# A change to a kernel

A Trainium2 kernel in raw Bass. Each change is traced through the code before it is run; then its result is given, and at the end why.

## The inputs

The reference program's inputs, by name, type and shape:

~~~text
x: float32 [1250, 768]
src: int32 [40000]
dst: int32 [40000]
L0_gnn_W1: float32 [768, 1024]
L0_gnn_a_src1: float32 [4, 256]
L0_gnn_a_dst1: float32 [4, 256]
L0_gnn_b1: float32 [1024]
L0_gnn_g1: float32 [1024]
L0_gnn_be1: float32 [1024]
L0_gnn_Wr1: float32 [768, 1024]
L0_gnn_br1: float32 [1024]
L0_gnn_W2: float32 [1024, 768]
L0_gnn_a_src2: float32 [1, 768]
L0_gnn_a_dst2: float32 [1, 768]
L0_gnn_b2: float32 [768]
L0_gnn_g2: float32 [768]
L0_gnn_be2: float32 [768]
L0_gnn_Wr2: float32 [1024, 768]
L0_gnn_br2: float32 [768]
L0_ffn_W1: float32 [8, 768, 384]
L0_ffn_b1: float32 [8, 384]
L0_ffn_W2: float32 [8, 384, 768]
L0_ffn_b2: float32 [8, 768]
L0_ffn_Wr: float32 [768, 8]
L0_ffn_br: float32 [8]
~~~

## The kernel

This version passes the check below. Parts that the changes do not touch are left out, as marked.

~~~python
from contextlib import ExitStack
import numpy as np
import concourse.bass as bass
from concourse import mybir
F32 = mybir.dt.float32
BF16 = mybir.dt.bfloat16
I32 = mybir.dt.int32
U32 = mybir.dt.uint32
I16 = mybir.dt.int16
U16 = mybir.dt.uint16
ALU = mybir.AluOpType
ACT = mybir.ActivationFunctionType
AX = mybir.AxisListType.X
ds = bass.ds
N, D = 1250, 768
TP, NT = 125, 10
H, HC = 4, 256
C1 = H * HC
# ... lines 19 to 24 left out
PW, NP = 2 * WD, NW // 2
# ... lines 26 to 28 left out
W1C = C1 + 8
KD, K1 = D // 128, C1 // 128
X2 = 2 * D
# ... lines 32 to 37 stand in the diff
EPS = 1e-5
SLOPE = 0.2
MAGIC = 12582912.0
CHUNKS = [(0, 4), (4, 4), (8, 2)]
XW = HC + 1
D2 = D // 2
# ... lines 44 to 49 stand in the diff
LM2 = (4 * 512, 0)
# ... lines 51 to 56 stand in the diff
        self.eng, self.sem, self.base, self.n = eng, sem, 0, 0
    def link(self, ins):
        self.n += 1
        ins.then_inc(self.sem, 1)
        self.eng.wait_ge(self.sem, self.base + self.n)
    def enter(self, trip, per):
        self.kept = self.base + self.n
        self.per = per
        self.base, self.n = self.kept + trip * per, 0
    def leave(self, passes):
        assert self.n == self.per, (self.n, self.per)
        self.base, self.n = self.kept + passes * self.per, 0
def gnn_ffn(nc, x, src, dst, W1, a_src1, a_dst1, b1, g1, be1, Wr1, br1, W2, a_src2, a_dst2, b2, g2, be2, Wr2,
# ... lines 70 to 73 left out
    xs_d = nc.dram_tensor("xs_d", (E * CAP, XR), F32, kind="Internal").ap()
    out_t = out.rearrange("(t p) d -> t p d", p=TP)
    with ExitStack() as ctx:
        def region(name, words):
            return ctx.enter_context(nc.sbuf_tensor(name, [128, words], F32))
        def sem(name):
            return ctx.enter_context(nc.semaphore(name))
        RX = region("RX", NT * D)
        RW1 = region("RW1", KD * (W1C + C1))
        RC = region("RC", NT * N // 2)
        RW2X = region("RW2X", K1 * X2 + NT * H * XW)
        RW2 = RW2X[:, 0:K1 * X2]
        RXL = RW2X[:, K1 * X2:K1 * X2 + NT * H * XW]
        RB = region("RB", 3 * C1 + 16)
        RK = region("RK", 1276)
        def carver(reg):
            at = [0]
            def take(words, rows=128):
                v = reg[0:rows, at[0]:at[0] + words]
                at[0] += words
                assert at[0] <= reg.shape[1], (at[0], reg.shape)
                return v
            return take
        def r3(v, a):
            return v.rearrange("p (a b) -> p a b", a=a)
        k = carver(RK)
        ident = k(128)
        upper = k(TP, TP)
        identb = k(63).bitcast(BF16)[0:TP, 0:TP]
        negib = k(63).bitcast(BF16)[0:TP, 0:TP]
        ones = k(TP)
# ... lines 105 to 107 left out
        mv = k(2, TP)
        veps = k(1, TP)
        rstd = k(1, TP)
# ... lines 111 to 122 left out
        base8 = k(8, TP)
# ... lines 124 to 126 left out
        ohs = k(8, TP)
        acum = k(8, TP)
        posn = k(8, TP)
        jnk8 = k(8, TP)
        posf = k(2, TP)
        fbr_bc = k(8, TP)
        nmx = k(2, TP)
# ... lines 134 to 136 left out
        gsum = k(2, TP)
        gex = r3(k(2 * 8, TP), 2)
        lgk = r3(k(2 * 8, TP), 2)
        tok = k(NT, TP).bitcast(I32)
        wr_sb = r3(k(KD * E), KD)
# ... lines 142 to 188 left out
        s0 = NT * 2 * DW
# ... lines 190 to 199 left out
        lmt2 = RW1[0:TP, 4 * N:5 * N].bitcast(BF16).rearrange("p (s m d) -> p s m d", s=2, m=NT)
        jas2 = RW1[0:TP, 0:4 * D].rearrange("p (s m c w) -> p s m c w", s=2, m=2, c=2)
        jmax2 = r3(RW1[0:TP, 2 * N:4 * N], 2)
        c = carver(RX)
        r2row = c(2 * N, TP)
# ... lines 205 to 218 stand in the diff
        pausea = d(1, 1)
        cnt_f = d(8, 1)
        n_f = d(8, 1)
        incl = d(8, 1)
        one8 = d(8, 1)
        jump = d(8, 1)
        iota32 = d(32, 1)
        slot_f = r3(d(4 * 32, 1), 4)
        slot_i = r3(d(4 * 32, 1).bitcast(I32), 4)
# ... lines 228 to 251 stand in the diff
        ld_x0 = sem("ld_x0")
        ld_x1 = sem("ld_x1")
        ld_x = sem("ld_x")
# ... lines 255 to 337 left out
        norm2_done = sem("norm2_done")
        xr_loaded = [sem(f"xr_loaded{i}") for i in range(2)]
        x1_ready = sem("x1_ready")
        x1_stored = [sem(f"x1_stored{i}") for i in range(2)]
        xf_ready = sem("xf_ready")
        xf_turned = sem("xf_turned")
        xf_kept = sem("xf_kept")
        router_done = sem("router_done")
# ... lines 346 to 357 stand in the diff
        mm1_done = sem("mm1_done")
        h_added = sem("h_added")
        h_ready = sem("h_ready")
        h_turned = sem("h_turned")
        h_kept = sem("h_kept")
        mm2_done = sem("mm2_done")
        y_ready = sem("y_ready")
        y_stored = sem("y_stored")
        gate_arg = sem("gate_arg")
        gate_exp = sem("gate_exp")
        tg_kept = sem("tg_kept")
        gate_set = sem("gate_set")
        tok_ready = sem("tok_ready")
        y_drained = sem("y_drained")
        base_loaded = sem("base_loaded")
        bias_ready = sem("bias_ready")
        block = ctx.enter_context(nc.Block())
        def step_wait(eng, i):
            p, m = divmod(i, NT)
            if m == NT - 1:
# ... lines 378 to 383 stand in the diff
        @block.sync
        def _(sp):
            x_t = x.rearrange("(t p) d -> t p d", p=TP)
# ... lines 387 to 395 left out
            sp.dma_start(abc[:, 0, :], a_src1.rearrange("h c -> (h c)")[None, :].to_broadcast([128, C1])).then_inc(ld_a, 16)
            sp.dma_start(abc[:, 1, :], a_dst1.rearrange("h c -> (h c)")[None, :].to_broadcast([128, C1])).then_inc(ld_a, 16)
# ... lines 398 to 467 left out
            for m, w in enumerate((b2, g2)):
                sp.dma_start(bia2[:, m, :], w[None, :].to_broadcast([TP, D])).then_inc(ld_d, 16)
            def load_expert(e):
                w0 = (e % WRING) * WE
                sp.dma_start(wbuf[:, w0:w0 + KD * FI].rearrange("p (k f) -> p k f", k=KD),
# ... lines 473 to 510 stand in the diff
                sp.sem_inc(w_ready, 1)
            for i in range(2):
                sp.wait_ge(x1_stored[i], 32 * HT)
        @block.gpsimd
        def _(pool):
            own = Chain(pool, pool_own)
            g = nc.gpsimd
            own.link(g.memset(ident, 0.0))
# ... lines 519 to 558 left out
            g.memset(xl[:, :, :, HC:XW], 1.0).then_inc(ones_ready, 1)
            with pool.Fori(0, NT) as t:
                pool.wait_ge(var_ready, t + NT + 1)
                g.tensor_tensor(rstd, veps, mhalf, ALU.pow).then_inc(rstd_ready, 1)
            pool.wait_ge(tile_done, HT * PASSES)
            g.memset(xl2[:, :, 0:1, D2:DW], 1.0).then_inc(ones2_ready, 1)
            for i in range(2):
# ... lines 566 to 611 stand in the diff
                hold(0)
                put_rows()
                g.tensor_copy(tok_g, tgr_i[:, ds(at, 1)]).then_inc(tok_ready, 1)
                pool.wait_ge(tok_ready, n * 2 + 1)
                pool.wait_ge(y_stored, before)
                hold(1)
                get_rows()
                pool.wait_ge(y_stored, n * 16)
                hold(2)
                g.tensor_copy(tok_s, tgr_i[:, ds(at, 1)]).then_inc(tok_ready, 1)
            pool.wait_ge(tok_ready, total * 2)
            pool.wait_ge(y_ready, total)
# ... lines 624 to 628 left out
        def _(dve):
# ... lines 630 to 846 left out
            for t in range(NT):
# ... lines 848 to 852 left out
                v.tensor_tensor_reduce(out=jmax2[:, t % 2, :], in0=as2_bc, in1=PSA[0:TP, LM2[t % 2]:LM2[t % 2] + N], scale=1.0,
                                       scalar=3 * NEG, op0=ALU.add, op1=ALU.max,
                                       accum_out=mx[:, 0, t:t + 1]).then_inc(max2_step, 1)
# ... lines 856 to 876 left out
            def d_norm(t):
# ... lines 878 to 885 left out
                last.then_inc(norm2_done, 1)
                dve.wait_ge(norm2_done, t + 1)
                d_stats(hb2[b])
            def d_x1(t):
                b = t % 2
                own.link(v.scalar_tensor_tensor(hb2[b], hb2[b], mv[:, 0:1], bia2[:, 1, :], ALU.subtract, ALU.mult))
                dve.wait_ge(rstd_ready, 2 * NT + 2 * t + 1)
                dve.wait_ge(xr_loaded[b], 32 * (t // 2 + 1))
                v.scalar_tensor_tensor(xr[b], hb2[b], rstd, xr[b], ALU.mult, ALU.add).then_inc(x1_ready, 1)
                dve.wait_ge(x1_ready, t + 1)
                d_stats(xr[b])
# ... lines 897 to 910 stand in the diff
                own.link(v.max_index(ix8, mx8, lgk[:, b, :]))
                own.link(v.tensor_copy(ixf, ix8))
                v.tensor_scalar(oh[:, 0, :], iota8, ixf[:, 0:1], None, ALU.is_equal)
                own.link(v.tensor_scalar(oh[:, 1, :], iota8, ixf[:, 1:2], None, ALU.is_equal))
                v.tensor_tensor(ohs, oh[:, 0, :], oh[:, 1, :], ALU.add).then_inc(top_ready, 1)
                v.tensor_scalar(nmx[:, b:b + 1], mx8[:, 0:1], -1.0, None, ALU.mult).then_inc(gate_arg, 1)
# ... lines 917 to 996 stand in the diff
            def xt_keep(t):
                act.wait_ge(xt_turned, t + 1)
                s.copy(xTt[t][:, 0:4, :].rearrange("p a b -> p (a b)"), ps[6][:, 0:4 * TP]).then_inc(xt_ready, 1)
                s.copy(xTt[t][:, 4:6, :].rearrange("p a b -> p (a b)"), ps[7][:, 0:2 * TP]).then_inc(xt_ready, 1)
            def dense_keep(t, c):
                act.wait_ge(dense_done, 3 * t + c + 1)
                if c == 0:
                    last = s.copy(xl[:, t, 0:2, 0:HC], r3(ps[0][0:TP, :], 2))
                elif c == 1:
# ... lines 1006 to 1136 left out
            for c, (b0, nb) in enumerate(CHUNKS):
                act.wait_ge(asb2_done, c + 1)
                s.copy(as2_bc[:, b0 * TP:(b0 + nb) * TP], ps[c][0:TP, 0:nb * TP]).then_inc(asb2_kept, 1)
            for t in range(2, NT):
                mask2(t)
            for c in range(5):
                act.wait_ge(rrow2_done, c + 1)
                s.copy(r2row[:, c * 500:(c + 1) * 500], ps[RR2[c]][0:TP, 0:500]).then_inc(rrow2_kept, 1)
            act.wait_ge(rrow2_kept, 5)
            for m in range(NT):
                if m == NT - 1:
                    act.wait_ge(res2_done, NT)
                s.activation(p2[m], r2row[:, 0:N], ACT.Exp, bias=as2c[:, m:m + 1])
# ... lines 1150 to 1162 stand in the diff
                return act.snap((n % TR) * (1 + E), min_val=0, max_val=(TR - 1) * (1 + E))
            def xs_keep(n):
# ... lines 1165 to 1182 stand in the diff
                s.copy(gate_now, tgr[:, ds(at, 1)]).then_inc(gate_set, 1)
                act.wait_ge(gate_set, n + 1)
                s.activation(fb2g, fb2_bc[:, ds(e * D, D)], ACT.Copy, scale=gate_now).then_inc(bias_ready, 1)
            def gelu(n):
                act.wait_ge(h_added, n + 1)
                s.activation(gb, gb, ACT.Gelu).then_inc(h_ready, 1)
            def h_keep(n):
                act.wait_ge(h_turned, n + 1)
# ... lines 1191 to 1211 stand in the diff
        def _(pe):
            mm = nc.tensor.matmul
            tr = nc.tensor.transpose
            idt = ident[0:TP, 0:TP]
# ... lines 1216 to 1234 left out
            def dense(t, c):
                bank, c0, c1 = ((0, 0, 2 * HC), (1, 2 * HC, 3 * HC), (4, 3 * HC, W1C))[c]
# ... lines 1237 to 1447 left out
            def d_row(t, m):
                pe.wait_ge(prob2_ready, m + 1)
                if m == 0 and t >= 3:
                    pe.wait_ge(norm2_done, t - 2)
                for c in range(2):
                    last = mm(ps[PAIR[t % 3][c]][0:TP, 0:DW - c], p2[m][:, t * TP:(t + 1) * TP], xl2[:, m, c, 0:DW - c],
# ... lines 1454 to 1456 left out
            def d_route(t):
                pe.wait_ge(xf_ready, t + 1)
                if t == 0:
# ... lines 1460 to 1479 stand in the diff
                for t in range(2):
                    d_row(t, m)
            pe.wait_ge(ld_wr, 32)
            for t in range(2, NT):
# ... lines 1484 to 1552 stand in the diff
        "L0_ffn_br"]
def kernel(**inputs):
    import concourse.bacc as bacc
# ... lines 1556 to 1558 left out
    for name in _INS:
        a = np.ascontiguousarray(inputs[name])
        arrays[f"in_{name}"] = a
        args.append(nc.dram_tensor(f"in_{name}", a.shape, mybir.dt.from_np(a.dtype), kind="ExternalInput").ap())
    args.append(nc.dram_tensor("out_0", (N, D), F32, kind="ExternalOutput").ap())
# ... lines 1564 to 1566 left out
~~~

## The check

Each version is built for the chip and then run in the instruction-level simulator with its race detector on. The run must end, and the outputs must be finite and agree with the reference within bounds. A version can fail by a data race, a semaphore race, a deadlock, NaN or inf, wrong values, a read of memory that it has not written, or a refusal by the build. The simulator fills memory that was never written with NaN and refuses most reads of bytes that still belong to an earlier tile. The race detector takes semaphore waits and drains, with what follows from them, as order. Queue order serves between TensorE's matmuls and transposes, except in the row-tile case below; on another engine it does not order a compute instruction's write after an earlier compute instruction's read, whatever the distance. It also counts as data races, when nothing orders them, two engines on one PSUM bank and 32-partition quadrant, reads included; two matmuls from different row tiles of one tiling mode into one bank and quadrant; and two Pool instructions in which different Q7 cores both read or both write the same 16 partitions, the cores being counted from each operand's start partition. A wait on an engine's compute instruction covers its earlier compute instructions. Most reads of SBUF or PSUM bytes last written under another tensor's name are refused, padding included.

## Change 1, to the kernel above

~~~diff
--- before.py
+++ after.py
@@ -32,6 +32,7 @@
 E, FI = 8, 384
 KF = FI // 128
 CAP = 1280
+ALWAYS = (0, 2, 5)
 XR = D + 1 + E
 NONE = 1 << 20
 NEG = -1.0e30
@@ -44,6 +45,8 @@
 DW = D2 + 1
 HN = N // 2
 HT = NT // 2
+EARLY, CUT = 3, 6
+W0 = 4 * D
 PASSES = 2 * H
 EBUF = 4
 LM = (5 * 512, 2 * 512)
@@ -51,6 +54,8 @@
 RB2 = (3, 7)
 RR2 = (0, 1, 2, 4, 5)
 PAIR = ((0, 1), (2, 4), (5, 6))
+M1, M2 = (2, 1, 2), (4, 7)
+RT = (NT - 1) * (7,) + (0,)
 ROUTE = (9, 18, 26, 34, 43, 51, 60, 69, 78)
 class Chain:
     def __init__(self, eng, sem):
@@ -205,14 +210,18 @@
         p2 = [RW1[0:TP, m * N:(m + 1) * N] for m in range(NT - 1)] + [c(N, TP)]
         xr = [c(D, TP), RB[0:TP, 2 * D:3 * D]]
         xfr = [c(XR, TP), RB[0:TP, 3 * D:3 * D + XR]]
+        b0 = 3 * N + D + XR
+        xfr8 = RX[0:TP, b0 + KD * 128:b0 + KD * 128 + XR]
         as2_bc = c(N, TP)
         e2b = as2_bc
-        hb2 = [c(D, TP)]
+        hb2 = [RX[0:TP, NT * D - D:NT * D]]
         bia2 = r3(RB[0:TP, 0:2 * D], 2)
         WE = KD * FI + KF * D
         WRING = 4
-        wbuf = RW2X[:, 0:WRING * WE]
-        d = carver(RXL[:, s0:NT * H * XW])
+        wbuf = RW2X[:, W0:W0 + WRING * WE]
+        hb2.append(RXL[0:TP, s0:s0 + D])
+        xfT = r3(RXL[:, s0 + D:s0 + D + KD * TP], KD)
+        d = carver(RXL[:, s0 + D + KD * TP:NT * H * XW])
         pos_all = r3(d(NT * 2, TP).bitcast(U32), NT)
         mx8 = d(8, TP)
         pausep = d(5, 1)
@@ -228,24 +237,40 @@
         iscr2 = d(32, 1).bitcast(I32)
         past = r3(d(32 * (E - 1), 1), 32)
         hops = r3(d(32 * (E - 1), 1), 32)
-        xfT = r3(d(KD * TP), KD)
-        hb2.append(d(D, TP))
-        f = carver(RW1)
-        xs = f(XR)
-        xsT = r3(f(KD * 128), KD)
+        cut8 = d(8, 1)
+        hopm = d(8, 1)
+        iotam = d(32, 1)
+        full8 = d(8, 1)
+        inc8 = d(8, 1)
+        past3 = r3(d(EARLY * E, 1), EARLY)
+        hops3 = r3(d(EARLY * E, 1), EARLY)
+        early_f = d(2 * EARLY, 1)
+        early_i = d(2 * EARLY, 1).bitcast(I32)
+        f = carver(RW2[:, 0:W0])
+        xs = [f(XR), f(XR)]
         gb = f(FI)
         hT = r3(f(KF * 128), KF)
+        fb1e = [f(FI)]
+        f = carver(RX[:, b0:NT * D - D])
+        xsT = r3(f(KD * 128), KD)
+        fb2g = f(D)
+        f = carver(RX[:, 0:2 * N])
         ya = f(D)
         yb = f(D)
+        f(XR - D)
+        xs.append(RX[:, D:D + XR])
         base = f(D)
-        fb2g = f(D)
         TR = 4
         tgr = f(TR * (1 + E))
         tgr_i = tgr.bitcast(I32)
         gate_now = f(1)
         tok_g = f(1).bitcast(I32)
         tok_s = f(1).bitcast(I32)
+        f = carver(RW1)
         fb1_bc = f(E * FI)
+        wearly = [wbuf[:, 0:WE], wbuf[:, WE:2 * WE], f(WE)]
+        f = carver(RW1[:, (NT - 1) * N:KD * (W1C + C1)])
+        fb1e += [f(FI), f(FI)]
         fb2_bc = RC[:, 0:E * D]
         PSA = ctx.enter_context(nc.psum_tensor("PSA", [128, 8 * 512], F32))
         ps = [PSA[:, i * 512:(i + 1) * 512] for i in range(8)]
@@ -346,12 +371,16 @@
         top_ready = sem("top_ready")
         rank_done = sem("rank_done")
         pos_ready = sem("pos_ready")
-        rows_sent = sem("rows_sent")
+        rows_sent = [sem(f"rows_sent{i}") for i in range(2)]
         count_done = sem("count_done")
         slots_ready = sem("slots_ready")
         w_in = [sem(f"w_in{i}") for i in range(E)]
         w_ready = sem("w_ready")
         ld_fb = sem("ld_fb")
+        ld_fb1e = sem("ld_fb1e")
+        ld_fb2 = sem("ld_fb2")
+        early_ready = sem("early_ready")
+        we_in = [sem(f"we_in{i}") for i in range(EARLY)]
         xs_loaded = sem("xs_loaded")
         xs_turned = sem("xs_turned")
         xs_kept = sem("xs_kept")
@@ -378,6 +407,10 @@
                 eng.wait_ge(tile_done, HT * (p + 1))
             else:
                 eng.wait_ge(row_step, (NT - 1) * p + m + 1)
+        def row_of(t):
+            return xfr8 if t == NT - 2 else xfr[0] if t == NT - 1 else xfr[t % 2]
+        def xs_of(n):
+            return xs[n] if isinstance(n, int) and n < EARLY else xs[0]
         def rows(eng, o, i, s):
             eng.dma_start(o[0:112], i[0:112]).then_inc(s, 16)
             eng.dma_start(o[112:TP], i[112:TP]).then_inc(s, 16)
@@ -473,38 +506,61 @@
                              F1[e].rearrange("(k p) f -> p k f", p=128)).then_inc(w_in[e], 16)
                 sp.dma_start(wbuf[:, w0 + KD * FI:w0 + WE].rearrange("p (k f) -> p k f", k=KF),
                              F2[e].rearrange("(k p) f -> p k f", p=128)).then_inc(w_in[e], 16)
+            def load_early(i, e):
+                sp.dma_start(wearly[i][:, 0:KD * FI].rearrange("p (k f) -> p k f", k=KD),
+                             F1[ds(e, 1)].rearrange("o (k p) f -> p (o k) f", p=128)).then_inc(we_in[i], 16)
+                sp.dma_start(wearly[i][:, KD * FI:WE].rearrange("p (k f) -> p k f", k=KF),
+                             F2[ds(e, 1)].rearrange("o (k p) f -> p (o k) f", p=128)).then_inc(we_in[i], 16)
             def load_xr(t):
                 rows(sp, xr[t % 2], xr_d[t], xr_loaded[t % 2])
             for i in range(2):
                 sp.wait_ge(xr_stored[i], 32 * HT)
                 load_xr(i)
             sp.wait_ge(res2_done, NT)
-            load_expert(0)
-            load_expert(1)
             sp.wait_ge(prob2_ready, NT)
-            sp.dma_start(fb2_bc.rearrange("p (e f) -> p e f", e=E), fb2[None].to_broadcast([128, E, D])).then_inc(ld_fb, 16)
+            sp.dma_start(fb2_bc.rearrange("p (e f) -> p e f", e=E), fb2[None].to_broadcast([128, E, D])).then_inc(ld_fb2, 16)
             for t in range(NT):
+                if t == CUT + 2:
+                    sp.wait_ge(early_ready, 1)
+                    who = [sp.value_load(early_i[0:1, i:i + 1], min_val=0, max_val=E - 1) for i in range(EARLY)]
+                    first = [sp.value_load(early_i[0:1, EARLY + i:EARLY + i + 1], min_val=0, max_val=E * CAP - 128)
+                             for i in range(EARLY)]
+                    for i in range(2):
+                        sp.wait_ge(rows_sent[i], 32 * (CUT // 2))
+                    for i in range(EARLY):
+                        sp.dma_start(xs[i], xs_d[ds(first[i], 128), :]).then_inc(xs_loaded, 16)
+                    for i in range(2):
+                        load_early(i, who[i])
+                    sp.dma_start(fb1e[0], fb1[ds(who[0], 1), :].to_broadcast([128, FI])).then_inc(ld_fb1e, 16)
                 if t == NT - 1:
                     sp.wait_ge(row2_done, NT)
-                    sp.dma_start(fb1_bc.rearrange("p (e f) -> p e f", e=E),
-                                 fb1[None].to_broadcast([128, E, FI])).then_inc(ld_fb, 16)
+                    for i in range(1, EARLY):
+                        sp.dma_start(fb1e[i], fb1[ds(who[i], 1), :].to_broadcast([128, FI])).then_inc(ld_fb1e, 16)
+                    load_early(2, who[2])
                 sp.wait_ge(x1_ready, t + 1)
                 rows(sp, out_t[t], xr[t % 2], x1_stored[t % 2])
                 if t + 2 < NT:
                     sp.wait_ge(x1_stored[t % 2], 32 * (t // 2 + 1))
                     sp.wait_ge(xf_ready, t + 1)
                     load_xr(t + 2)
-            for e in range(2):
-                sp.wait_ge(w_in[e], 32)
-                sp.sem_inc(w_ready, 1)
-            sp.wait_ge(rows_sent, 32 * NT)
-            sp.dma_start(xs, xs_d[0:128, :]).then_inc(xs_loaded, 16)
+            sp.wait_ge(slots_ready, 1)
+            row = sp.value_load(slot_i[0:1, 1, EARLY:EARLY + 1], min_val=0, max_val=E * CAP - 128)
+            sp.wait_ge(mm2_done, 1)
+            load_expert(0)
+            for i in range(2):
+                sp.wait_ge(rows_sent[i], 32 * HT)
+            sp.wait_ge(xs_turned, 1)
+            sp.wait_ge(tg_kept, 1)
+            sp.dma_start(xs[0], xs_d[ds(row, 128), :]).then_inc(xs_loaded, 16)
+            sp.dma_start(fb1_bc.rearrange("p (e f) -> p e f", e=E), fb1[None].to_broadcast([128, E, FI])).then_inc(ld_fb, 16)
+            sp.wait_ge(mm2_done, 2)
+            load_expert(1)
             load_expert(2)
+            sp.wait_ge(router_done, NT)
             load_expert(3)
-            sp.wait_ge(slots_ready, 1)
-            for e in range(2, E):
+            for e in range(E):
                 if e >= WRING:
-                    used = sp.value_load(slot_i[0:1, 2, e - WRING:e - WRING + 1], min_val=0, max_val=27)
+                    used = sp.value_load(slot_i[0:1, 2, e - WRING:e - WRING + 1], min_val=0, max_val=31)
                     sp.wait_ge(mm2_done, used)
                     load_expert(e)
                 sp.wait_ge(w_in[e], 32)
@@ -566,46 +622,62 @@
                 pool.wait_ge(xr_stored[i], 32 * HT)
             own.link(g.iota(iscr2, pattern=[[1, 32]], base=0, channel_multiplier=0))
             own.link(g.tensor_copy(iota32, iscr2))
+            own.link(g.tensor_scalar(iotam, iota32, float(-EARLY), None, ALU.add))
             own.link(g.memset(one8, 1.0))
             pool.wait_ge(xs_zeroed, NT * 16)
             def scatter(t):
-                if t:
-                    pool.wait_ge(rows_sent, 32 * t)
+                pool.wait_ge(rows_sent[t % 2], 32 * (t // 2))
                 pool.wait_ge(pos_ready, t + 1)
+                if t == CUT:
+                    pool.wait_ge(xs_loaded, 16 * EARLY)
                 for m in range(2):
                     g.indirect_dma_start(out=xs_d, out_offset=bass.IndirectOffsetOnAxis(ap=pos_all[:, t, m:m + 1], axis=0),
-                                         in_=xfr[t % 2], in_offset=None).then_inc(rows_sent, 16)
+                                         in_=row_of(t), in_offset=None).then_inc(rows_sent[t % 2], 16)
+            def hold(i):
+                g.tensor_tensor(pausep[:, i:i + 1], one8[:, 0:1], one8[:, 0:1], ALU.mult)
+            def ring(n):
+                return pool.snap((n % TR) * (1 + E), min_val=0, max_val=(TR - 1) * (1 + E))
+            last_row = pool.to_reg(N - 1)
+            last_early = pool.to_reg(CUT * TP - 1)
+            def get_rows(of=out, last=last_row):
+                g.indirect_dma_start(out=base, out_offset=None, in_=of,
+                                     in_offset=bass.IndirectOffsetOnAxis(ap=tok_g, axis=0), bounds_check=last,
+                                     oob_is_err=False).then_inc(base_loaded, 16)
+            def put_rows():
+                g.indirect_dma_start(out=out, out_offset=bass.IndirectOffsetOnAxis(ap=tok_s, axis=0), in_=yb,
+                                     in_offset=None, bounds_check=last_row, oob_is_err=False).then_inc(y_stored, 16)
             for t in range(NT):
                 for m in range(2):
                     pool.wait_ge(var_ready, 2 * NT + 2 * t + m + 1)
                     g.tensor_tensor(rstd, veps, mhalf, ALU.pow).then_inc(rstd_ready, 1)
+                    if t == NT - 1 and m == 0:
+                        pool.wait_ge(tg_kept, 1)
+                        g.tensor_copy(tok_g, tgr_i[:, 0:1])
+                        g.tensor_copy(tok_s, tgr_i[:, 0:1]).then_inc(tok_ready, 2)
+                        for i in range(2):
+                            pool.wait_ge(x1_stored[i], 32 * (CUT // 2))
+                        pool.wait_ge(tok_ready, 2)
+                        get_rows(out[0:CUT * TP, :], last_early)
                 if t:
                     scatter(t - 1)
             scatter(NT - 1)
+            for n in range(1, EARLY):
+                pool.wait_ge(tg_kept, n + 1)
+                pool.wait_ge(y_ready, n)
+                put_rows()
+                at = n * (1 + E)
+                g.tensor_copy(tok_g, tgr_i[:, at:at + 1]).then_inc(tok_ready, 1)
+                pool.wait_ge(tok_ready, n * 2 + 1)
+                pool.wait_ge(y_stored, n * 16)
+                get_rows(out[0:CUT * TP, :], last_early)
+                g.tensor_copy(tok_s, tgr_i[:, at:at + 1]).then_inc(tok_ready, 1)
             pool.wait_ge(slots_ready, 1)
             for i in range(2):
                 pool.wait_ge(x1_stored[i], 32 * HT)
-            def hold(i):
-                g.tensor_tensor(pausep[:, i:i + 1], one8[:, 0:1], one8[:, 0:1], ALU.mult)
-            def ring(n):
-                return pool.snap((n % TR) * (1 + E), min_val=0, max_val=(TR - 1) * (1 + E))
-            def get_rows():
-                g.indirect_dma_start(out=base, out_offset=None, in_=out,
-                                     in_offset=bass.IndirectOffsetOnAxis(ap=tok_g, axis=0), bounds_check=last_row,
-                                     oob_is_err=False).then_inc(base_loaded, 16)
-            def put_rows():
-                g.indirect_dma_start(out=out, out_offset=bass.IndirectOffsetOnAxis(ap=tok_s, axis=0), in_=yb,
-                                     in_offset=None, bounds_check=last_row, oob_is_err=False).then_inc(y_stored, 16)
-            total = pool.value_load(slot_i[0:1, 2, 7:8], min_val=1, max_val=27)
-            last_row = pool.to_reg(N - 1)
-            pool.wait_ge(tg_kept, 1)
-            g.tensor_copy(tok_g, tgr_i[:, 0:1])
-            g.tensor_copy(tok_s, tgr_i[:, 0:1]).then_inc(tok_ready, 2)
-            pool.wait_ge(tok_ready, 2)
-            get_rows()
-            with pool.Fori(1, total) as n:
+            total = pool.value_load(slot_i[0:1, 2, 7:8], min_val=EARLY + 1, max_val=30)
+            with pool.Fori(EARLY, total) as n:
                 at = ring(n)
-                before = pool.value_load(slot_i[0:1, 3, ds(n, 1)], min_val=16, max_val=16 * 27)
+                before = pool.value_load(slot_i[0:1, 3, ds(n, 1)], min_val=16, max_val=16 * 31)
                 pool.wait_ge(tok_ready, n * 2)
                 pool.wait_ge(tg_kept, n + 1)
                 pool.wait_ge(y_ready, n)
@@ -897,14 +969,17 @@
             def d_xf(t):
                 b = t % 2
                 dve.wait_ge(rstd_ready, 2 * NT + 2 * t + 2)
-                if t >= 2:
-                    dve.wait_ge(rows_sent, 32 * (t - 1))
+                if t >= NT - 2:
+                    dve.wait_ge(rows_sent[0], 32 * (HT - 1))
                     dve.wait_ge(xf_turned, t - 1)
-                v.tensor_scalar(xfr[b][:, 0:D], xr[b], mv[:, 0:1], rstd, ALU.subtract, ALU.mult).then_inc(xf_ready, 1)
+                elif t >= 2:
+                    dve.wait_ge(rows_sent[b], 32 * (t // 2))
+                    dve.wait_ge(xf_turned, t - 1)
+                v.tensor_scalar(row_of(t)[:, 0:D], xr[b], mv[:, 0:1], rstd, ALU.subtract, ALU.mult).then_inc(xf_ready, 1)
             def d_top(t):
                 b = t % 2
                 dve.wait_ge(router_done, t + 1)
-                own.link(v.tensor_tensor(lgk[:, b, :], ps[7][0:TP, 256:264], fbr_bc, ALU.add))
+                own.link(v.tensor_tensor(lgk[:, b, :], ps[RT[t]][0:TP, 256:264], fbr_bc, ALU.add))
                 v.memset(pause, 0.0)
                 own.link(v.max(mx8, lgk[:, b, :]))
                 v.memset(pause, 0.0)
@@ -917,80 +992,112 @@
             def d_pos(t):
                 b = t % 2
                 dve.wait_ge(rank_done, t + 1)
-                own.link(v.tensor_tensor(posn, ps[7][0:TP, 272:280], base8, ALU.add))
+                own.link(v.tensor_tensor(posn, ps[RT[t]][0:TP, 272:280], base8, ALU.add))
                 own.link(v.tensor_tensor(acum, acum, ohs, ALU.add))
                 for m in range(2):
                     own.link(v.tensor_tensor(jnk8, oh[:, m, :], posn, ALU.mult))
                     own.link(v.tensor_reduce(posf[:, m:m + 1], jnk8, AX, ALU.add))
                 dve.wait_ge(gate_exp, t + 1)
                 own.link(v.reciprocal(gsum[:, b:b + 1], gsum[:, b:b + 1]))
-                v.tensor_scalar(xfr[b][:, D + 1:XR], gex[:, b, :], gsum[:, b:b + 1], None, ALU.mult)
-                v.tensor_copy(xfr[b][:, D:D + 1].bitcast(I32), tok[:, t:t + 1])
+                v.tensor_scalar(row_of(t)[:, D + 1:XR], gex[:, b, :], gsum[:, b:b + 1], None, ALU.mult)
+                v.tensor_copy(row_of(t)[:, D:D + 1].bitcast(I32), tok[:, t:t + 1])
                 v.tensor_copy(pos_all[:, t, :], posf).then_inc(pos_ready, 1)
                 dve.wait_ge(pos_ready, t + 1)
+                if t == CUT:
+                    own.link(v.tensor_scalar(full8, ps[7][0:1, 288:296], 1.0 / 128, -0.498, ALU.mult, ALU.add))
+                    own.link(v.tensor_scalar(full8, full8, MAGIC, -MAGIC, ALU.add, ALU.add))
+                    own.link(v.tensor_tensor_scan(inc8, one8, full8, 0.0, ALU.mult, ALU.add))
+                    own.link(v.tensor_tensor(hopm, inc8, full8, ALU.subtract))
+                    own.link(v.tensor_scalar(hopm, hopm, float(EARLY), None, ALU.min))
+                    own.link(v.scalar_tensor_tensor(cut8, inc8, float(EARLY), hopm, ALU.min, ALU.subtract))
+                    own.link(v.tensor_scalar(cut8, cut8, 128.0, None, ALU.mult))
+                    own.link(v.tensor_tensor(hopm[:, 0:E - 1], cut8[:, 1:E], cut8[:, 0:E - 1], ALU.subtract))
+                    own.link(v.tensor_scalar(full8, full8, -128.0, float(CAP), ALU.mult, ALU.add))
+                    own.link(v.tensor_tensor(past3, iota32[:, 0:EARLY, None].to_broadcast([1, EARLY, E]),
+                                             inc8[:, None, :].to_broadcast([1, EARLY, E]), ALU.is_ge))
+                    own.link(v.tensor_tensor(hops3, past3, full8[:, None, :].to_broadcast([1, EARLY, E]), ALU.mult))
+                    own.link(v.tensor_reduce(early_f[:, 0:EARLY], past3, AX, ALU.add))
+                    own.link(v.tensor_reduce(early_f[:, EARLY:2 * EARLY], hops3, AX, ALU.add))
+                    own.link(v.scalar_tensor_tensor(early_f[:, EARLY:2 * EARLY], iota32[:, 0:EARLY], 128.0,
+                                                    early_f[:, EARLY:2 * EARLY], ALU.mult, ALU.add))
+                    v.tensor_copy(early_i, early_f).then_inc(early_ready, 1)
+            def expert(n):
+                return dve.value_load(slot_i[0:1, 0, ds(n, 1)], min_val=0, max_val=E - 1)
+            def add_b1(n):
+                if isinstance(n, int):
+                    bias, bank = fb1e[n], M1[n]
+                else:
+                    bias, bank = fb1_bc[:, ds(expert(n) * FI, FI)], M1[0]
+                dve.wait_ge(mm1_done, n + 1)
+                if not (isinstance(n, int) and n == 0):
+                    dve.wait_ge(h_turned, n)
+                v.tensor_tensor(gb, ps[bank][:, 0:FI], bias, ALU.add).then_inc(h_added, 1)
+            def add_b2(n):
+                dve.wait_ge(mm2_done, n + 1)
+                dve.wait_ge(bias_ready, n + 1)
+                if not (isinstance(n, int) and n == 0):
+                    dve.wait_ge(y_ready, n)
+                for m in range(2):
+                    last = v.scalar_tensor_tensor(ya[:, m * 384:(m + 1) * 384], ps[M2[m]][:, 0:384], gate_now,
+                                                  fb2g[:, m * 384:(m + 1) * 384], ALU.mult, ALU.add)
+                last.then_inc(y_drained, 1)
+                dve.wait_ge(y_drained, n + 1)
+                dve.wait_ge(base_loaded, n * 16 + 16)
+                if isinstance(n, int):
+                    dve.wait_ge(xs_turned, EARLY)
+                    dve.wait_ge(tg_kept, EARLY)
+                if not (isinstance(n, int) and n == 0):
+                    dve.wait_ge(y_stored, n * 16)
+                v.tensor_tensor(yb, ya, base, ALU.add).then_inc(y_ready, 1)
             dve.wait_ge(ld_d, 32)
             dve.wait_ge(ld_wr, 32)
             for t in range(NT):
                 d_norm(t)
-                if t:
+                if 1 <= t < NT - 1:
                     d_top(t - 1)
                 d_x1(t)
-                if t:
+                if 1 <= t < NT - 1:
                     d_pos(t - 1)
                 d_xf(t)
-            d_top(NT - 1)
-            d_pos(NT - 1)
+            dve.wait_ge(ld_fb1e, 16 * EARLY)
+            add_b1(0)
+            for t in (NT - 2, NT - 1):
+                d_top(t)
+                d_pos(t)
+            add_b1(1)
             dve.wait_ge(count_done, 1)
-            own.link(v.tensor_copy(cnt_f, ps[7][0:1, 0:8]))
+            own.link(v.tensor_tensor(cnt_f, ps[0][0:1, 0:8], cut8, ALU.subtract))
             own.link(v.tensor_scalar(n_f, cnt_f, 1.0 / 128, 127.0 / 128 - 0.498, ALU.mult, ALU.add))
             own.link(v.tensor_scalar(n_f, n_f, MAGIC, -MAGIC, ALU.add, ALU.add))
-            own.link(v.tensor_scalar(n_f[:, 0:1], n_f[:, 0:1], 1.0, None, ALU.max))
+            for e in ALWAYS:
+                own.link(v.tensor_scalar(n_f[:, e:e + 1], n_f[:, e:e + 1], 1.0, None, ALU.max))
             own.link(v.tensor_tensor_scan(incl, one8, n_f, 0.0, ALU.mult, ALU.add))
             own.link(v.tensor_scalar(jump, n_f, -128.0, float(CAP), ALU.mult, ALU.add))
-            own.link(v.tensor_tensor(past, iota32[:, :, None].to_broadcast([1, 32, E - 1]),
+            own.link(v.tensor_tensor(jump[:, 0:E - 1], jump[:, 0:E - 1], hopm[:, 0:E - 1], ALU.add))
+            own.link(v.tensor_tensor(past, iotam[:, :, None].to_broadcast([1, 32, E - 1]),
                                      incl[:, None, 0:E - 1].to_broadcast([1, 32, E - 1]), ALU.is_ge))
             own.link(v.tensor_tensor(hops, past, jump[:, None, 0:E - 1].to_broadcast([1, 32, E - 1]), ALU.mult))
-            v.tensor_reduce(slot_f[:, 0, :], past, AX, ALU.add)
+            own.link(v.tensor_reduce(slot_f[:, 0, :], past, AX, ALU.add))
+            v.tensor_copy(slot_f[:, 0, 0:EARLY], early_f[:, 0:EARLY])
             own.link(v.tensor_reduce(slot_f[:, 1, :], hops, AX, ALU.add))
-            own.link(v.scalar_tensor_tensor(slot_f[:, 1, :], iota32, 128.0, slot_f[:, 1, :], ALU.mult, ALU.add))
-            own.link(v.tensor_scalar(slot_f[:, 1, :], slot_f[:, 1, :], float(E * CAP - 128), None, ALU.min))
+            own.link(v.scalar_tensor_tensor(slot_f[:, 1, :], iotam, 128.0, slot_f[:, 1, :], ALU.mult, ALU.add))
+            own.link(v.tensor_scalar(slot_f[:, 1, :], slot_f[:, 1, :], cut8[:, 0:1], float(E * CAP - 128), ALU.add, ALU.min))
             own.link(v.tensor_tensor(hops, past, n_f[:, None, 0:E - 1].to_broadcast([1, 32, E - 1]), ALU.mult))
             own.link(v.tensor_reduce(slot_f[:, 3, :], hops, AX, ALU.add))
-            own.link(v.tensor_scalar(slot_f[:, 3, :], slot_f[:, 3, :], 1.0, 16.0, ALU.max, ALU.mult))
-            own.link(v.tensor_copy(slot_f[:, 2, 0:8], incl))
-            own.link(v.tensor_scalar(slot_f[:, 2, 8:9], incl[:, 7:8], -1.0, None, ALU.add))
+            own.link(v.tensor_scalar(slot_f[:, 3, :], slot_f[:, 3, :], float(EARLY), 16.0, ALU.add, ALU.mult))
+            own.link(v.tensor_scalar(slot_f[:, 2, 0:8], incl, float(EARLY), None, ALU.add))
+            own.link(v.tensor_scalar(slot_f[:, 2, 8:9], incl[:, 7:8], EARLY - 1.0, None, ALU.add))
             v.tensor_copy(slot_i, slot_f).then_inc(slots_ready, 1)
             dve.wait_ge(slots_ready, 1)
-            def expert(n):
-                return dve.value_load(slot_i[0:1, 0, ds(n, 1)], min_val=0, max_val=E - 1)
-            def add_b1(n):
-                if isinstance(n, int) and n == 0:
-                    e = 0
-                else:
-                    e = expert(n)
-                dve.wait_ge(mm1_done, n + 1)
-                if not (isinstance(n, int) and n == 0):
-                    dve.wait_ge(h_turned, n)
-                v.tensor_tensor(gb, ps[2][:, 0:FI], fb1_bc[:, ds(e * FI, FI)], ALU.add).then_inc(h_added, 1)
-            def add_b2(n):
-                dve.wait_ge(mm2_done, n + 1)
-                dve.wait_ge(bias_ready, n + 1)
-                dve.wait_ge(y_ready, n)
-                for m in range(2):
-                    last = v.scalar_tensor_tensor(ya[:, m * 384:(m + 1) * 384], ps[4 + m][:, 0:384], gate_now,
-                                                  fb2g[:, m * 384:(m + 1) * 384], ALU.mult, ALU.add)
-                last.then_inc(y_drained, 1)
-                dve.wait_ge(y_drained, n + 1)
-                dve.wait_ge(base_loaded, n * 16 + 16)
-                dve.wait_ge(y_stored, n * 16)
-                v.tensor_tensor(yb, ya, base, ALU.add).then_inc(y_ready, 1)
-            dve.wait_ge(ld_fb, 32)
-            total = dve.value_load(slot_i[0:1, 2, 7:8], min_val=1, max_val=27)
-            add_b1(0)
-            with dve.Fori(1, total) as n:
+            add_b2(0)
+            add_b1(2)
+            add_b2(1)
+            dve.wait_ge(ld_fb, 16)
+            total = dve.value_load(slot_i[0:1, 2, 7:8], min_val=EARLY + 1, max_val=30)
+            with dve.Fori(EARLY, total) as n:
                 add_b1(n)
                 add_b2(n - 1)
-            add_b2(dve.value_load(slot_i[0:1, 2, 8:9], min_val=0, max_val=26))
+            add_b2(dve.value_load(slot_i[0:1, 2, 8:9], min_val=EARLY, max_val=29))
         @block.scalar
         def _(act):
             s = nc.scalar
@@ -1150,13 +1257,12 @@
                 if m:
                     act.wait_ge(exp2_joined, m)
                 s.activation(e2b, r2row[:, N:2 * N], ACT.Exp, bias=as2_sl[:, m:m + 1]).then_inc(exp2_ready, 1)
-            for t in range(NT):
+            def xf_keep(t):
                 act.wait_ge(xf_turned, t + 1)
+                if t == NT - 1:
+                    act.wait_ge(router_done, t)
                 s.copy(xfT[:, 0:4, :], r3(ps[3][:, 0:4 * TP], 4)).then_inc(xf_kept, 1)
-                s.copy(xfT[:, 4:6, :], r3(ps[7][:, 0:2 * TP], 2)).then_inc(xf_kept, 1)
-                act.wait_ge(gate_arg, t + 1)
-                s.activation(gex[:, t % 2, :], lgk[:, t % 2, :], ACT.Exp, bias=nmx[:, t % 2:t % 2 + 1],
-                             accum_out=gsum[:, t % 2:t % 2 + 1]).then_inc(gate_exp, 1)
+                s.copy(xfT[:, 4:6, :], r3(ps[RT[t]][:, 0:2 * TP], 2)).then_inc(xf_kept, 1)
             def tg_at(n):
                 if isinstance(n, int):
                     return (n % TR) * (1 + E)
@@ -1165,18 +1271,21 @@
                 act.wait_ge(xs_turned, n + 1)
                 if not (isinstance(n, int) and n == 0):
                     act.wait_ge(mm1_done, n)
-                s.copy(xsT[:, 0:4, :], r3(ps[0][:, 0:512], 4)).then_inc(xs_kept, 1)
-                s.copy(xsT[:, 4:6, :], r3(ps[1][:, 0:256], 2)).then_inc(xs_kept, 1)
+                s.copy(xsT[:, 0:4, :], r3(ps[5][:, 0:512], 4)).then_inc(xs_kept, 1)
+                s.copy(xsT[:, 4:6, :], r3(ps[6][:, 0:256], 2)).then_inc(xs_kept, 1)
                 at = tg_at(n)
-                s.copy(tgr[:, ds(at, 1 + E)].bitcast(I32), xs[:, D:XR].bitcast(I32)).then_inc(tg_kept, 1)
+                s.copy(tgr[:, ds(at, 1 + E)].bitcast(I32), xs_of(n)[:, D:XR].bitcast(I32)).then_inc(tg_kept, 1)
             def load_xs(n):
                 row = act.value_load(slot_i[0:1, 1, ds(n, 1)], min_val=0, max_val=E * CAP - 128)
                 act.wait_ge(xs_turned, n)
                 act.wait_ge(tg_kept, n)
-                act.dma_start(xs, xs_d[ds(row, 128), :]).then_inc(xs_loaded, 16)
+                act.dma_start(xs[0], xs_d[ds(row, 128), :]).then_inc(xs_loaded, 16)
             def bias2(n):
-                e = act.value_load(slot_i[0:1, 0, ds(n, 1)], min_val=0, max_val=E - 1)
-                at = act.snap(tg_at(n) + e + 1, min_val=1, max_val=TR * (1 + E) - 1)
+                if isinstance(n, int):
+                    e = act.value_load(early_i[0:1, n:n + 1], min_val=0, max_val=E - 1)
+                else:
+                    e = act.value_load(slot_i[0:1, 0, ds(n, 1)], min_val=0, max_val=E - 1)
+                at = act.snap(e + (tg_at(n) + 1), min_val=1, max_val=TR * (1 + E) - 1)
                 if not (isinstance(n, int) and n == 0):
                     act.wait_ge(y_drained, n)
                 act.wait_ge(tg_kept, n + 1)
@@ -1191,21 +1300,40 @@
                 if not (isinstance(n, int) and n == 0):
                     act.wait_ge(mm2_done, n)
                 s.copy(hT, r3(ps[3][:, 0:FI], KF)).then_inc(h_kept, 1)
-            xs_keep(0)
+            for t in range(NT):
+                if t == NT - 2:
+                    xs_keep(0)
+                if t < NT - 1:
+                    xf_keep(t)
+                if t == NT - 2:
+                    xs_keep(1)
+                    xf_keep(NT - 1)
+                act.wait_ge(gate_arg, t + 1)
+                s.activation(gex[:, t % 2, :], lgk[:, t % 2, :], ACT.Exp, bias=nmx[:, t % 2:t % 2 + 1],
+                             accum_out=gsum[:, t % 2:t % 2 + 1]).then_inc(gate_exp, 1)
+            gelu(0)
+            h_keep(0)
+            xs_keep(2)
+            act.wait_ge(ld_fb2, 16)
+            act.wait_ge(early_ready, 1)
+            act.wait_ge(rows_sent[0], 32 * HT)
+            gelu(1)
+            bias2(0)
+            h_keep(1)
+            bias2(1)
+            gelu(2)
+            h_keep(2)
             act.wait_ge(slots_ready, 1)
-            total = act.value_load(slot_i[0:1, 2, 7:8], min_val=1, max_val=27)
-            load_xs(1)
-            gelu(0)
-            xs_keep(1)
-            load_xs(2)
-            h_keep(0)
-            with act.Fori(1, total) as n:
+            total = act.value_load(slot_i[0:1, 2, 7:8], min_val=EARLY + 1, max_val=30)
+            xs_keep(EARLY)
+            load_xs(EARLY + 1)
+            with act.Fori(EARLY, total) as n:
                 gelu(n)
                 bias2(n - 1)
                 xs_keep(n + 1)
                 load_xs(n + 2)
                 h_keep(n)
-            bias2(act.value_load(slot_i[0:1, 2, 8:9], min_val=0, max_val=26))
+            bias2(act.value_load(slot_i[0:1, 2, 8:9], min_val=EARLY, max_val=29))
             act.wait_ge(xs_loaded, act.snap(total * 16 + 32))
             s.copy(pausea, one8[:, 0:1])
         @block.tensor
@@ -1460,20 +1588,81 @@
                     pe.wait_ge(xr_ready, NT)
                 else:
                     pe.wait_ge(xf_kept, 2 * t)
-                    pe.wait_ge(pos_ready, t)
+                    if t < NT - 1:
+                        pe.wait_ge(pos_ready, t)
                 for kk in range(KD):
-                    last = tr(ps[(3, 7)[kk // 4]][:, (kk % 4) * TP:(kk % 4 + 1) * TP], xfr[t % 2][:, kk * 128:(kk + 1) * 128],
+                    last = tr(ps[(3, RT[t])[kk // 4]][:, (kk % 4) * TP:(kk % 4 + 1) * TP], row_of(t)[:, kk * 128:(kk + 1) * 128],
                               idt)
                 last.then_inc(xf_turned, 1)
             def d_logits(t):
                 pe.wait_ge(xf_kept, 2 * t + 2)
                 for kk in range(KD):
-                    last = mm(ps[7][0:TP, 256:264], xfT[:, kk, :], wr_sb[:, kk, :], start=(kk == 0), stop=(kk == KD - 1))
+                    last = mm(ps[RT[t]][0:TP, 256:264], xfT[:, kk, :], wr_sb[:, kk, :], start=(kk == 0), stop=(kk == KD - 1))
                 last.then_inc(router_done, 1)
             def d_rank(t):
                 pe.wait_ge(top_ready, t + 1)
-                mm(ps[7][0:TP, 272:280], upper[0:TP, :], ohs, start=True, stop=False)
-                mm(ps[7][0:TP, 272:280], ones[0:TP, 0:TP], acum, start=False, stop=True).then_inc(rank_done, 1)
+                if t == CUT:
+                    mm(ps[7][0:1, 288:296], ones[0:TP, 0:1], acum, start=True, stop=True)
+                mm(ps[RT[t]][0:TP, 272:280], upper[0:TP, :], ohs, start=True, stop=False)
+                mm(ps[RT[t]][0:TP, 272:280], ones[0:TP, 0:TP], acum, start=False, stop=True).then_inc(rank_done, 1)
+            def expert(n):
+                return pe.value_load(slot_i[0:1, 0, ds(n, 1)], min_val=0, max_val=E - 1)
+            def xs_turn(n):
+                if isinstance(n, int) and n == 0:
+                    pe.wait_ge(norm2_done, NT - 1)
+                else:
+                    pe.wait_ge(xs_kept, 2 * n)
+                pe.wait_ge(xs_loaded, 16 * EARLY if isinstance(n, int) and n < EARLY else 16 * (n + 1))
+                for kk in range(KD):
+                    last = tr(ps[5 + kk // 4][:, (kk % 4) * 128:(kk % 4 + 1) * 128], xs_of(n)[:, kk * 128:(kk + 1) * 128], ident)
+                last.then_inc(xs_turned, 1)
+            def mm1(n, k0=0, k1=KD):
+                if isinstance(n, int) and n < EARLY:
+                    w, w0, bank = wearly[n], 0, M1[n]
+                else:
+                    w = wbuf
+                    e = expert(n)
+                    w0, bank = pe.snap((e % WRING) * WE, min_val=0, max_val=(WRING - 1) * WE), M1[0]
+                if k0 == 0:
+                    if isinstance(n, int) and n < EARLY:
+                        pe.wait_ge(we_in[n], 32)
+                    else:
+                        pe.wait_ge(w_ready, e + 1)
+                    pe.wait_ge(xs_kept, 2 * n + 2)
+                    if isinstance(n, int) and n == 1:
+                        pe.wait_ge(norm2_done, NT)
+                    elif not (isinstance(n, int) and n == 0):
+                        pe.wait_ge(h_added, n)
+                for kk in range(k0, k1):
+                    last = mm(ps[bank][:, 0:FI], xsT[:, kk, :], w[:, ds(w0 + kk * FI, FI)], start=(kk == 0),
+                              stop=(kk == KD - 1))
+                if k1 == KD:
+                    last.then_inc(mm1_done, 1)
+            def mm2(n):
+                if isinstance(n, int):
+                    w, w0 = wearly[n], KD * FI
+                else:
+                    w = wbuf
+                    w0 = pe.snap((expert(n) % WRING) * WE + KD * FI, min_val=0, max_val=WRING * WE)
+                pe.wait_ge(h_kept, n + 1)
+                if isinstance(n, int) and n == 0:
+                    pe.wait_ge(pos_ready, NT - 1)
+                else:
+                    pe.wait_ge(y_drained, n)
+                for kk in range(KF):
+                    for c in range(2):
+                        last = mm(ps[M2[c]][:, 0:384], hT[:, kk, :], w[:, ds(w0 + kk * D + c * 384, 384)],
+                                  start=(kk == 0), stop=(kk == KF - 1))
+                last.then_inc(mm2_done, 1)
+            def h_turn(n):
+                pe.wait_ge(h_ready, n + 1)
+                if isinstance(n, int) and n == 0:
+                    pe.wait_ge(xf_kept, 2 * NT)
+                else:
+                    pe.wait_ge(h_kept, n)
+                for kk in range(KF):
+                    last = tr(ps[3][:, kk * 128:(kk + 1) * 128], gb[:, kk * 128:(kk + 1) * 128], ident)
+                last.then_inc(h_turned, 1)
             pe.wait_ge(ones2_ready, 1)
             pe.wait_ge(rrow2_kept, 5)
             for m in range(NT):
@@ -1484,69 +1673,46 @@
                 for m in range(NT):
                     d_row(t, m)
                     step = (t - 2) * NT + m
+                    if step == ROUTE[NT - 2]:
+                        xs_turn(0)
                     if step in ROUTE:
                         d_route(ROUTE.index(step))
                     if step - 2 in ROUTE:
                         d_logits(ROUTE.index(step - 2))
                     if step - 5 in ROUTE:
                         d_rank(ROUTE.index(step - 5))
-            for t in (NT - 2, NT - 1):
-                if t == NT - 1:
-                    d_route(t)
-                d_logits(t)
-                d_rank(t)
+            d_logits(NT - 2)
+            mm1(0)
+            xs_turn(1)
+            d_route(NT - 1)
+            mm1(1, 0, 1)
+            d_rank(NT - 2)
+            d_logits(NT - 1)
+            mm1(1, 1, 4)
+            d_rank(NT - 1)
+            mm1(1, 4, KD)
+            h_turn(0)
+            xs_turn(2)
             pe.wait_ge(pos_ready, NT)
-            mm(ps[7][0:1, 0:8], ones[0:TP, 0:1], acum, start=True, stop=True).then_inc(count_done, 1)
-            def expert(n):
-                return pe.value_load(slot_i[0:1, 0, ds(n, 1)], min_val=0, max_val=E - 1)
-            def xs_turn(n):
-                pe.wait_ge(xs_loaded, 16 * (n + 1))
-                if not (isinstance(n, int) and n == 0):
-                    pe.wait_ge(xs_kept, 2 * n)
-                for kk in range(KD):
-                    last = tr(ps[kk // 4][:, (kk % 4) * 128:(kk % 4 + 1) * 128], xs[:, kk * 128:(kk + 1) * 128], ident)
-                last.then_inc(xs_turned, 1)
-            def mm1(n):
-                e = 0 if isinstance(n, int) and n == 0 else expert(n)
-                w0 = 0 if isinstance(n, int) and n == 0 else pe.snap((e % WRING) * WE, min_val=0, max_val=(WRING - 1) * WE)
-                pe.wait_ge(w_ready, e + 1)
-                pe.wait_ge(xs_kept, 2 * n + 2)
-                if not (isinstance(n, int) and n == 0):
-                    pe.wait_ge(h_added, n)
-                for kk in range(KD):
-                    last = mm(ps[2][:, 0:FI], xsT[:, kk, :], wbuf[:, ds(w0 + kk * FI, FI)], start=(kk == 0),
-                              stop=(kk == KD - 1))
-                last.then_inc(mm1_done, 1)
-            def mm2(n):
-                e = expert(n)
-                w0 = pe.snap((e % WRING) * WE + KD * FI, min_val=0, max_val=WRING * WE)
-                pe.wait_ge(h_kept, n + 1)
-                if not (isinstance(n, int) and n == 0):
-                    pe.wait_ge(y_drained, n)
-                for kk in range(KF):
-                    for c in range(2):
-                        last = mm(ps[4 + c][:, 0:384], hT[:, kk, :], wbuf[:, ds(w0 + kk * D + c * 384, 384)],
-                                  start=(kk == 0), stop=(kk == KF - 1))
-                last.then_inc(mm2_done, 1)
-            def h_turn(n):
-                pe.wait_ge(h_ready, n + 1)
-                if not (isinstance(n, int) and n == 0):
-                    pe.wait_ge(h_kept, n)
-                for kk in range(KF):
-                    last = tr(ps[3][:, kk * 128:(kk + 1) * 128], gb[:, kk * 128:(kk + 1) * 128], ident)
-                last.then_inc(h_turned, 1)
-            xs_turn(0)
-            mm1(0)
+            mm(ps[0][0:1, 0:8], ones[0:TP, 0:1], acum, start=True, stop=True).then_inc(count_done, 1)
+            mm2(0)
+            h_turn(1)
+            mm1(2)
+            mm2(1)
+            h_turn(2)
             pe.wait_ge(slots_ready, 1)
-            total = pe.value_load(slot_i[0:1, 2, 7:8], min_val=1, max_val=27)
-            xs_turn(1)
-            h_turn(0)
-            with pe.Fori(1, total) as n:
+            total = pe.value_load(slot_i[0:1, 2, 7:8], min_val=EARLY + 1, max_val=30)
+            xs_turn(EARLY)
+            mm1(EARLY)
+            xs_turn(EARLY + 1)
+            mm2(EARLY - 1)
+            h_turn(EARLY)
+            with pe.Fori(EARLY + 1, total) as n:
                 mm1(n)
                 xs_turn(n + 1)
                 mm2(n - 1)
                 h_turn(n)
-            mm2(pe.value_load(slot_i[0:1, 2, 8:9], min_val=0, max_val=26))
+            mm2(pe.value_load(slot_i[0:1, 2, 8:9], min_val=EARLY, max_val=29))
 _INS = ["x", "src", "dst", "L0_gnn_W1", "L0_gnn_a_src1", "L0_gnn_a_dst1", "L0_gnn_b1", "L0_gnn_g1", "L0_gnn_be1",
         "L0_gnn_Wr1", "L0_gnn_br1", "L0_gnn_W2", "L0_gnn_a_src2", "L0_gnn_a_dst2", "L0_gnn_b2", "L0_gnn_g2",
         "L0_gnn_be2", "L0_gnn_Wr2", "L0_gnn_br2", "L0_ffn_W1", "L0_ffn_b1", "L0_ffn_W2", "L0_ffn_b2", "L0_ffn_Wr",
~~~

### Trace

1. Hunks in diff order.
   - `ALWAYS`, `EARLY=3`, `CUT=6`, `W0=3072`, `M1`, `M2` and `RT` are added.
   - Buffers: `xfr8`, `hb2`, `wbuf`, `xfT`, `xs` (three), `fb1e`, `wearly`, `xsT`, `fb2g`, `ya`, `yb` and `base` move or appear. Small tiles for the early plan are added to `d`.
   - Semaphores: `rows_sent` is split by parity. `ld_fb1e`, `ld_fb2`, `early_ready` and `we_in` are new.
   - SP: early loads at tile 8, and a new order of expert loads.
   - Pool: two scatters in flight, the first `get_rows` at tile 9, and an unrolled loop for n=1,2.
   - DVE: `row_of`, the early plan at t=6, and slot arithmetic offset by 3.
   - ACT and PE: the first three slots are interleaved with routing, over banks 5, 6, 2, 1, 4, 7, 0 and 3.

2. Space in `d`. RW2X has 12288+10280=22568 words. `s0`=7700, so `hb2[1]` is at 19988..20756, `xfT` at 20756..21506, and `d` holds 1062 words. The tiles add up: 20+8+5+1+40+32+256+32+448=842, then 64+48+12, which gives 966. It fits. `wbuf` ends at 3072+18432=21504, below `d`. Slot 3 overlaps `xfT` and `hb2[1]`, and `load_expert(3)` follows `sp.wait_ge(router_done, NT)`, by which point both have had their last use.

3. Space elsewhere. RW2[0:3072] takes 777*2+384+384+384=2706. RX from b0=5295 holds `xsT` to 6063 and `fb2g` to 6831, within 6912. `fb1e[1:]` ends at 12018 of 12336. `fb2g` overlaps `xfr8` (6063..6840). Can `bias2(0)` destroy tile 8 before it is scattered? `act.wait_ge(rows_sent[0], 32 * HT)` needs tiles 0,2,4,6,8, so this closes.

4. `xs[2]` is RX 768..1545, on top of `yb` (768..1536). The first write of `yb` follows `dve.wait_ge(xs_turned, EARLY)` and `tg_kept` at 3, which cover both readers.

5. Row buffers. Tile 8 uses `xfr8`; tile 9 uses `xfr[0]`, last used by tile 6. `rows_sent[0]` >= 128 means tiles 0,2,4,6 are sent, and `xf_turned` >= 8 covers the transposes. For t=7, `rows_sent[1]` >= 96 covers tiles 1,3,5. Each scatter pair adds 32 to one semaphore, and only full totals are awaited.

6. Early plan. At t=6 `acum` holds 750 tokens, so 1500 assignments. Full chunks number at least (1500-8*127)/128, hence at least 4, so three exist. Floor: 127 gives 0.494, which rounds to 0; 128 gives 0.502, which rounds to 1. `scatter(6)` waits for `xs_loaded` 48, so the early loads see only tiles 0..5, and `last_early`=749 bounds their tokens. The DVE read of `ps[7]` 288:296 comes after the `pos_ready` increment. Could `d_route(7)` hit bank 7 meanwhile? It also waits for `xf_ready` 8, which comes from `d_xf(7)`, later on DVE than that read. It closes.

7. Banks at the tail. `xs_turn(0)` at step 78 uses banks 5,6, last held by tile 8; `norm2_done` 9 frees them. `mm1(0)` uses bank 2, freed by tile 7. `d_route(9)` uses bank 0, held by tile 9, and `xf_ready` 10 follows `d_norm(9)`. `mm1(1)` in bank 1 waits for `norm2_done` 10. Its interleaved groups are in other banks, so no start flag clears its bits. `mm2(0)` in bank 7 waits for `pos_ready` 9, and the count in bank 0 waits for `pos_ready` 10.

8. Deadlock check. Pool at tile 7 waits for `xs_loaded` 48; SP needs `early_ready` from `d_pos(6)` and `xf_ready` 8, both available from earlier pool work. Pool at tile 9, m=0, waits for `tg_kept` 1, which needs only PE step 78 and `norm2_done` 9. DVE `add_b1(0)` needs `mm1_done` 1, issued after `d_logits(8)`. ACT `xs_keep(1)` needs `xs_turned` 2 and `mm1_done` 1, both ahead of `d_route(9)`. No cycle appears.

9. Loop totals. `xs_loaded` gets 3 early loads, SP's slot 3, then slots 4..total+1: total+2 loads, matching `total * 16 + 32`. PE peels slot 3 and loops from 4, with `mm2(2)` peeled too. With three `ALWAYS` experts, total is at least 6. `jump` gains `cut8[e+1]-cut8[e]`, so each expert's start lands after its cut rows.

10. The Pool token buffers, by hand. Before the loop: `g.tensor_copy(tok_s, tgr_i[:, 0:1]).then_inc(tok_ready, 2)`, then `pool.wait_ge(tok_ready, 2)`, then `get_rows`.
    - n=1: waits `tg_kept` 2 and `y_ready` 1; `put_rows` reads `tok_s`, covered by the wait for 2. `tok_g` is copied, making `tok_ready` 3, and 3 is awaited. Then `y_stored` 16 and `get_rows`, then `g.tensor_copy(tok_s, tgr_i[:, at:at + 1]).then_inc(tok_ready, 1)`, making 4.
    - n=2: waits `tg_kept` 3 and `y_ready` 2, then `put_rows()` reads `tok_s` as its offsets.

    Is the copy that makes `tok_ready` 4 awaited before that read? The next wait is `pool.wait_ge(tok_ready, n * 2 + 1)`=5, placed after `put_rows`. The `Fori` version has `pool.wait_ge(tok_ready, n * 2)` ahead of its `put_rows`; the unrolled one has no such line.

11. Does another wait imply it? `tg_kept` 3 comes from ACT `xs_keep(2)`, which reads nothing of Pool's `tok_s` copy. `y_ready` 2 comes from `add_b2(1)`, whose Pool-side waits are `base_loaded` 32 and `y_stored` 16. The first is completion of `get_rows` n=1, issued before the `tok_s` copy; the second precedes the copy too. Nothing on DVE, ACT or PE waits for `tok_ready`. No `hold` or other Pool engine instruction stands between the copy and `put_rows` either: the two are adjacent. The Trainium skill's GPSIMD Engine Reference says completion gates only what waits on the semaphore and does not hold back the next Pool instruction. Descriptor generation reads offsets of all 128 partitions, written by eight cores. The read is unordered.

12. The rest of that loop. At n=2 the `tok_g` copy overwrites offsets of `get_rows` n=1, covered through `base_loaded` 32 and `y_ready` 2. The `tok_s` copy follows `y_stored` 32. At n=3 the `Fori` waits for 6, so slot 2's store is ordered.

13. Weights. `load_expert(0)` after `mm2_done` 1 and `load_expert(1)` after 2 respect `wearly[0]` and `wearly[1]`; slot 2 sits over `xl2`, free after `row2_done`. `fb1_bc` lies over `p2`, free likewise.

14. Weighing. Layout, banks and wait cycles close. One access stays open on every schedule: the indirect store of slot 1 reads `tok_s` with no wait on the Pool copy that fills it. In time the copy would very likely be finished, so values would agree, but the detector goes by waits. The forecast is a data race on `tok_s` in the n=2 trip. The residual doubt is whether queue order on Pool is credited for a read after a write.

Verdict before the run: it fails with a data race (chance of passing: 30 in 100).

### Result

The version failed with a data race.

~~~text
RaceCondition: Single-core race (core 0)
READ(RX) without proper synchronization with prior op WRITE(RX) which is Pool instruction #115, but this READ is only synchronized with Pool instructions through #113.
Prior Instruction I-765 :  PL TensorCopy out=[dt.int32@RX_set+2351:[[7680, 128], [1, 1]]] in=[dt.int32@RX_set+2322:[[7680, 128], [1, 1]]]  update:S[tok_ready]++1
Current Instruction I-768 :  PL DMACopy wait:S[y_ready]>=2 out=[dt.float32@out_0_set:[[768, 1250], [1, 768]]] in=[dt.float32@RX_set+768:[[7680, 128], [1, 768]], dt.int32@RX_set+2351:[[7680, 128], [1, 1]], R[Pool_val_1249_626]] queue=qPoolDynamic mode=Copy oob_is_err=False cce_op=AluOpType.bypass single_packet=False ant_dge_precooked=False  update:S[y_stored]+=16
~~~

## Trying a fix

Steps 10 and 11 found this. I-765 is the n=1 `tok_s` copy into RX word 2351, Pool #115, raising `tok_ready` to 4; I-768 is the n=2 `put_rows`, which reads that word ordered only through #113. The repair supplies the `tok_ready` wait of `n * 2` before the store.

~~~diff
--- before.py
+++ after.py
@@ -663,4 +663,5 @@
             scatter(NT - 1)
             for n in range(1, EARLY):
+                pool.wait_ge(tok_ready, n * 2)
                 pool.wait_ge(tg_kept, n + 1)
                 pool.wait_ge(y_ready, n)
~~~

The wait asks for 2 at n=1 and 4 at n=2, counts that earlier Pool copies alone supply, so it orders the copy before the indirect store and adds no wait cycle. At n=3 the `Fori` already asks for 6. No buffer or count changes. The risk left is a fault further on, in the slot loop or the expert loads, that the stop at I-768 hid; a recount of those waits shows none. Chance of passing: 80 in 100.

The patched version passed the check.

The run confirms that the one missing `tok_ready` wait was the fault that the check found, and the check found no second one in the slot loop or the expert loads. The patch cures the fault. It keeps all of the change: the wait counts only Pool's own copies, which come before the store in Pool's program anyway. The patched version was not run on a chip.

## Why change 1 failed

The message and the check give the rule: a Pool read of bytes that an earlier Pool instruction wrote needs a wait or a drain that covers the write, directly or through what follows from it. Before the change, the `Fori` supplied it.

The GPSIMD page says consecutive Pool instructions are no barrier between Q7 cores; whether stale offsets (slot 0's tokens) follow on a chip was not run. The copy would likely finish during the DMA and DVE work before `y_ready` 2.

The trace in hindsight. Steps 10 and 11 decided it, and both hold.

One side statement is false. Step 8 says `tg_kept` 1 "needs only PE step 78 and `norm2_done` 9". `xs_turn(0)` also waits for `xs_loaded` 48, and ACT reaches `xs_keep(0)` only after `gate_arg` 8. Neither closes a cycle.

The result settles step 14's doubt: queue order on Pool is not credited for this read after a write. Step 13's placing of `xl2` rests on a left-out line. The trace named no second fault, and the patched version showed none.

To carry over. When the first trips of a Pool loop are peeled or unrolled, compare the copy's waits with the loop's line by line: each indirect DMA must be ordered after the Pool copy that wrote its offsets. A wait for the value that the copy reaches does this; so does a wait that covers a later Pool compute instruction, a wait on another engine's work that itself followed the copy's completion, or a drain.
